# A change to a kernel

A Trainium2 kernel in Tile for eight cores. Each change is traced through the code before it is run; then its result is given, and at the end why.

## The inputs

From the reference program:

~~~python
kernel_name = 'mk_macaron_d1_jaxref_r8_32adeb'
~~~

The reference program's inputs, by name, type and shape, before any split over the cores:

~~~text
L0_attn_x: bfloat16 [16, 256, 128]
L0_attn_Wq: bfloat16 [128, 128]
L0_attn_Wk: bfloat16 [128, 128]
L0_attn_Wv: bfloat16 [128, 128]
L0_attn_Wo: bfloat16 [128, 128]
L0_ffn_Wg: bfloat16 [128, 8]
L0_ffn_W1: bfloat16 [8, 128, 512]
L0_ffn_b1: bfloat16 [8, 512]
L0_ffn_W2: bfloat16 [8, 512, 128]
L0_ffn_b2: bfloat16 [8, 128]
~~~

## The kernel

This version passes the check below.

~~~python
import numpy as np
from concourse import mybir
ALU = mybir.AluOpType
ACTF = mybir.ActivationFunctionType
AX = mybir.AxisListType
F32 = mybir.dt.float32
BF16 = mybir.dt.bfloat16
E, D, F, H, DK, S = 8, 128, 512, 16, 8, 256
SHIFT = 0.25
def input_shard_spec():
    return {"L0_attn_x": (("core_a", "core_b", "hbm"), None, None)}
def _rope_tables():
    pos = np.arange(S, dtype=np.float32)
    rates = np.float32(10000.0) ** (-(2.0 * np.arange(DK // 2, dtype=np.float32)) / DK)
    ang = pos[:, None] * rates[None, :].astype(np.float32)
    pair = (np.arange(D) % DK) // 2
    t = np.stack([np.cos(ang)[:, pair].T, np.sin(ang)[:, pair].T], axis=1)
    return np.ascontiguousarray(t.astype(np.float32))
def kernel(tc, ins, outs):
    nc = tc.nc
    x, out = ins["L0_attn_x"], outs[0]
    rope_d = nc.inline_tensor(_rope_tables(), name="rope_tables")
    km = np.zeros((128, 4), np.float32)
    km[np.arange(128), (np.arange(128) // DK) % 4] = 1.0
    km_d = nc.inline_tensor(km, name="head_rows")
    tie_d = nc.inline_tensor(
        np.broadcast_to(-2e-7 * np.arange(E, dtype=np.float32), (128, 2, E)).copy(), name="tie_order"
    )
    with (
        tc.sbuf_pool(name="const", bufs=1) as cp,
        tc.sbuf_pool(name="work", bufs=2) as wp,
        tc.sbuf_pool(name="hid", bufs=3) as hp,
        tc.psum_pool(name="ps", bufs=2) as pp,
    ):
        xt = [cp.tile([128, 2, D], BF16, name=f"x{s}") for s in range(2)]
        for s in range(2):
            nc.sync.dma_start(out=xt[s][:], in_=x[s].rearrange("(t p) d -> p t d", p=128))
        w1r = cp.tile([128, E, F], BF16, name="w1r")
        w1p = cp.tile([128, E, 4, 128], BF16, name="w1p")
        w2 = cp.tile([128, E, 4, D], BF16, name="w2")
        W1, W2 = ins["L0_ffn_W1"], ins["L0_ffn_W2"]
        wg16 = cp.tile([128, E], BF16, name="wg16")
        nc.scalar.dma_start(out=wg16[:], in_=ins["L0_ffn_Wg"][:, :])
        b1 = cp.tile([1, E * F], BF16, name="b1")
        nc.scalar.dma_start(out=b1[:], in_=ins["L0_ffn_b1"][:, :].flatten().unsqueeze(0))
        for a, b in ((0, 1), (1, 2), (2, 4), (4, 8)):
            nc.sync.dma_start(out=w1r[:, a:b, :], in_=W1[a:b].rearrange("e d f -> d e f"))
        for a, b in ((0, 2), (2, 4), (4, 8)):
            nc.scalar.dma_start(out=w2[:, a:b], in_=W2[a:b].rearrange("e (p c) d -> p e c d", c=4))
        watt = cp.tile([128, 4, 128], BF16, name="watt")
        for i, n in enumerate(("Wq", "Wk", "Wv", "Wo")):
            nc.sync.dma_start(out=watt[:, i, :], in_=ins["L0_attn_" + n][:, :])
        rope = cp.tile([128, 2, S], F32, name="rope")
        nc.sync.dma_start(out=rope[:], in_=rope_d[:, :, :])
        kmask = cp.tile([128, 4], F32, name="kmask")
        nc.sync.dma_start(out=kmask[:], in_=km_d[:, :])
        tie = cp.tile([128, 2, E], F32, name="tie")
        nc.sync.dma_start(out=tie[:], in_=tie_d[:, :, :])
        b2 = cp.tile([E, D], BF16, name="b2")
        nc.sync.dma_start(out=b2[:], in_=ins["L0_ffn_b2"][:, :])
        id32 = cp.tile([128, 128], F32, name="id32")
        idb = cp.tile([128, 128], BF16, name="idb")
        cen = cp.tile([128, 128], BF16, name="cen")
        caus = cp.tile([128, 128], BF16, name="caus")
        brow = cp.tile([1, 128], BF16, name="brow")
        nhalf = cp.tile([128, 2], F32, name="nhalf")
        wg = cp.tile([128, E], F32, name="wg")
        vaug = [cp.tile([128, 2, H, DK + 1], BF16, name=f"vaug{s}") for s in range(2)]
        nc.gpsimd.memset(nhalf[:], -0.5)
        nc.gpsimd.memset(id32[:], 0.0)
        nc.gpsimd.affine_select(out=id32[:], in_=id32[:], compare_op=ALU.not_equal, fill=1.0, base=0,
                                pattern=[[-1, 128]], channel_multiplier=1)
        nc.gpsimd.memset(cen[:], -1.0 / 128)
        nc.gpsimd.affine_select(out=cen[:], in_=cen[:], compare_op=ALU.not_equal, fill=127.0 / 128, base=0,
                                pattern=[[-1, 128]], channel_multiplier=1)
        nc.gpsimd.memset(brow[:], 1.0 / (128 * SHIFT))
        nc.gpsimd.tensor_copy(out=idb[:], in_=id32[:])
        nc.gpsimd.memset(caus[:], 1.0)
        nc.gpsimd.affine_select(out=caus[:], in_=caus[:], compare_op=ALU.is_ge, fill=0.0, base=0,
                                pattern=[[1, 128]], channel_multiplier=-1)
        for s in range(2):
            nc.gpsimd.memset(vaug[s][:], 1.0)
        nc.vector.tensor_copy(out=wg[:], in_=wg16[:])
        def ln_stats(src):
            st = wp.tile([128, 2, 6], F32, tag="st", name="st")
            mv = wp.tile([128, 2, 2], F32, tag="mv", name="mv")
            ve = wp.tile([128, 2], F32, tag="ve", name="ve")
            rs = wp.tile([128, 2], F32, tag="rs", name="rs")
            for t in range(2):
                nc.vector.bn_stats(out=st[:, t, :], in_=src[:, t, :])
            for t in range(2):
                nc.vector.bn_aggr(out=mv[:, t, :], in_=st[:, t, :])
            nc.vector.tensor_scalar(out=ve[:], in0=mv[:, :, 1], scalar1=1e-5, scalar2=None, op0=ALU.add)
            nc.gpsimd.tensor_tensor(out=rs[:], in0=ve[:], in1=nhalf[:], op=ALU.pow)
            return mv, rs
        def normalize(dst, src, mv, rs):
            for t in range(2):
                nc.vector.tensor_scalar(out=dst[:, t, :], in0=src[:, t, :], scalar1=mv[:, t, 0:1],
                                        scalar2=rs[:, t:t + 1], op0=ALU.subtract, op1=ALU.mult)
        def ffn_front(src):
            mv, rs = ln_stats(src)
            xn = wp.tile([128, 2, D], F32, tag="xn32", name="xn32")
            normalize(xn, src, mv, rs)
            tp = pp.tile([128, 2, 128], F32, tag="m", name="tp")
            for t in range(2):
                nc.tensor.transpose(tp[:, t, :], xn[:, t, :], id32[:])
            xT = wp.tile([128, 2, 128], BF16, tag="xT", name="xT")
            nc.scalar.activation(xT[:], tp[:], ACTF.Identity, bias=SHIFT)
            xT32 = wp.tile([128, 2, 128], F32, tag="xT32", name="xT32")
            nc.vector.tensor_copy(out=xT32[:], in_=tp[:])
            lg = pp.tile([128, 2, E], F32, tag="m", name="lg")
            for t in range(2):
                nc.tensor.matmul(lg[:, t, :], lhsT=xT32[:, t, :], rhs=wg[:], start=True, stop=True)
            l = wp.tile([128, 2, E], F32, tag="l", name="l")
            nc.vector.tensor_tensor(out=l[:], in0=lg[:], in1=tie[:], op=ALU.add)
            m8 = wp.tile([128, 2, 8], F32, tag="m8", name="m8")
            for t in range(2):
                nc.vector.max(out=m8[:, t, :], in_=l[:, t, :])
            sg = wp.tile([128, 2, E], F32, tag="sg", name="sg")
            nc.scalar.activation(sg[:], l[:], ACTF.Tanh, scale=0.5)
            nc.vector.tensor_scalar(out=sg[:], in0=sg[:], scalar1=0.25, scalar2=0.25, op0=ALU.mult, op1=ALU.add)
            g = wp.tile([128, 2, E], F32, tag="g", name="g")
            for t in range(2):
                nc.vector.scalar_tensor_tensor(out=g[:, t, :], in0=l[:, t, :], scalar=m8[:, t, 1:2],
                                               in1=sg[:, t, :], op0=ALU.is_ge, op1=ALU.mult)
            gp = pp.tile([E, 2, 128], F32, tag="m", name="gp")
            for t in range(2):
                nc.tensor.transpose(gp[:, t, :], g[:, t, :], id32[:])
            gT = wp.tile([E, 2, 128], BF16, tag="gT", name="gT")
            nc.vector.tensor_copy(out=gT[:], in_=gp[:])
            bp = pp.tile([128, 2, D], F32, tag="m", name="bp")
            for t in range(2):
                nc.tensor.matmul(bp[:, t, :], lhsT=gT[:, t, :], rhs=b2[:], start=True, stop=True)
            acc = wp.tile([128, 2, D], F32, tag="acc", name="acc")
            nc.vector.tensor_tensor(out=acc[:], in0=bp[:], in1=src[:], op=ALU.add)
            return xT, g, acc
        def prep_w1(e):
            ps = pp.tile([128, F], F32, tag="m", name="w1ps")
            nc.tensor.matmul(ps[:], lhsT=cen[:], rhs=w1r[:, e, :], start=True, stop=False)
            nc.tensor.matmul(ps[:], lhsT=brow[:], rhs=b1[:, e * F:(e + 1) * F], start=False, stop=True)
            src = ps[:].rearrange("d (p c) -> d c p", c=4)
            if e % 2 == 0:
                nc.scalar.copy(out=w1p[:, e], in_=src)
            else:
                nc.vector.tensor_copy(out=w1p[:, e], in_=src)
        def ffn_experts(front, dst, prep=False):
            xT, g, acc = front
            for e in range(E):
                if prep:
                    prep_w1(e)
                hps = pp.tile([128, 4, 2 * 128], F32, tag="h", name="hps")
                for c in range(4):
                    nc.tensor.matmul(hps[:, c, :], lhsT=w1p[:, e, c, :], rhs=xT[:], start=True, stop=True)
                h = hp.tile([128, 4, 2, 128], BF16, tag="h", name="h")
                nc.scalar.activation(h[:], hps[:], ACTF.Gelu_apprx_tanh)
                y = pp.tile([128, 2, D], F32, tag="y", name="y")
                for t in range(2):
                    for c in range(4):
                        nc.tensor.matmul(y[:, t, :], lhsT=h[:, c, t, :], rhs=w2[:, e, c, :],
                                         start=(c == 0), stop=(c == 3))
                for t in range(2):
                    o = acc if e < E - 1 else dst
                    nc.vector.scalar_tensor_tensor(out=o[:, t, :], in0=y[:, t, :], scalar=g[:, t, e:e + 1],
                                                   in1=acc[:, t, :], op0=ALU.mult, op1=ALU.add)
        def attn_front(src, s):
            mv, rs = ln_stats(src)
            xn = wp.tile([128, 2, D], BF16, tag="xn16", name="xn16")
            normalize(xn, src, mv, rs)
            tp = pp.tile([128, 2, 128], BF16, tag="m", name="tpb")
            for t in range(2):
                nc.tensor.transpose(tp[:, t, :], xn[:, t, :], idb[:])
            xT = wp.tile([128, 2, 128], BF16, tag="xTa", name="xTa")
            nc.vector.tensor_copy(out=xT[:], in_=tp[:])
            qk = wp.tile([128, 2, S], BF16, tag="qk", name="qk")
            for i in range(2):
                ps = pp.tile([128, 2, S], F32, tag="m", name="qkps")
                nc.tensor.matmul(ps[:, 0, :], lhsT=wT[:, i, :], rhs=xT[:], start=True, stop=True)
                nc.tensor.matmul(ps[:, 1, :], lhsT=wR[:, i, :], rhs=xT[:], start=True, stop=True)
                tmp = wp.tile([128, 2, S], BF16 if False else F32, tag="rt", name="rt")
                nc.vector.tensor_tensor(out=tmp[:], in0=ps[:], in1=rope[:], op=ALU.mult)
                nc.gpsimd.tensor_tensor(out=qk[:, i, :], in0=tmp[:, 0, :], in1=tmp[:, 1, :], op=ALU.add)
            kz = wp.tile([128, 4, S], BF16, tag="kz", name="kz")
            for j in range(4):
                nc.vector.tensor_scalar(out=kz[:, j, :], in0=qk[:, 1, :], scalar1=kmask[:, j:j + 1], scalar2=None,
                                        op0=ALU.mult)
            vp = pp.tile([128, 2, H, DK], F32, tag="m", name="vp")
            for t in range(2):
                nc.tensor.matmul(vp[:, t], lhsT=xT[:, t, :], rhs=wT[:, 2, :], start=True, stop=True)
            nc.vector.tensor_copy(out=vaug[s][:, :, :, 0:DK], in_=vp[:])
            return qk, kz
        def attn_scores(front, s):
            qk, kz = front
            o = pp.tile([128, 2, H, DK + 1], F32, tag="y", name="o")
            for w in range(8):
                j, r0 = w // 2, 2 * (w % 2)
                sp = pp.tile([128, 2, 512], F32, tag="h", name="sp")
                for i in range(2):
                    rows = slice(32 * (r0 + i), 32 * (r0 + i) + 32)
                    nc.tensor.matmul(sp[:, i, 0:256], lhsT=kz[rows, j, 0:128], rhs=qk[rows, 0, 0:256],
                                     start=True, stop=True)
                    nc.tensor.matmul(sp[:, i, 256:384], lhsT=kz[rows, j, 128:256], rhs=qk[rows, 0, 128:256],
                                     start=True, stop=True)
                p = hp.tile([128, 2, 3, 128], BF16, tag="p", name="p")
                nc.scalar.activation(p[:], sp[:, :, 0:384], ACTF.Exp, scale=float(DK) ** -0.5)
                for i in range(2):
                    nc.vector.tensor_tensor(out=p[:, i, 0::2, :], in0=p[:, i, 0::2, :],
                                            in1=caus[:].unsqueeze(1).broadcast_to([128, 2, 128]), op=ALU.mult)
                for i in range(2):
                    h = 4 * (r0 + i) + j
                    nc.tensor.matmul(o[:, 0, h, :], lhsT=p[:, i, 0, :], rhs=vaug[s][:, 0, h, :], start=True, stop=True)
                    nc.tensor.matmul(o[:, 1, h, :], lhsT=p[:, i, 1, :], rhs=vaug[s][:, 0, h, :], start=True, stop=False)
                    nc.tensor.matmul(o[:, 1, h, :], lhsT=p[:, i, 2, :], rhs=vaug[s][:, 1, h, :], start=False, stop=True)
            return o
        def attn_back(o, src):
            rc = wp.tile([128, 2, H], F32, tag="rc", name="rc")
            nc.vector.reciprocal(out=rc[:], in_=o[:, :, :, DK])
            on = wp.tile([128, 2, H, DK], BF16, tag="on", name="on")
            for t in range(2):
                nc.vector.tensor_tensor(out=on[:, t], in0=o[:, t, :, 0:DK],
                                        in1=rc[:, t].unsqueeze(2).broadcast_to([128, H, DK]), op=ALU.mult)
            tp = pp.tile([128, 2, 128], BF16, tag="m", name="otp")
            for t in range(2):
                nc.tensor.transpose(tp[:, t, :], on[:, t].rearrange("p h k -> p (h k)"), idb[:])
            oT = wp.tile([128, 2, 128], BF16, tag="oT", name="oT")
            nc.vector.tensor_copy(out=oT[:], in_=tp[:])
            ps = pp.tile([128, 2, D], F32, tag="m", name="aops")
            for t in range(2):
                nc.tensor.matmul(ps[:, t, :], lhsT=oT[:, t, :], rhs=wT[:, 3, :], start=True, stop=True)
            x2 = wp.tile([128, 2, D], F32, tag="x2", name="x2")
            nc.vector.tensor_tensor(out=x2[:], in0=ps[:], in1=src[:], op=ALU.add)
            return x2
        f1 = [ffn_front(xt[s]) for s in range(2)]
        x1 = [wp.tile([128, 2, D], F32, tag="x1", name=f"x1_{s}") for s in range(2)]
        ffn_experts(f1[0], x1[0], prep=True)
        wT = cp.tile([128, 4, 128], BF16, name="wT")
        wR = cp.tile([128, 2, 128], BF16, name="wR")
        wtp = pp.tile([128, 4, 128], BF16, tag="m", name="wtp")
        for i in range(4):
            nc.tensor.transpose(wtp[:, i, :], watt[:, i, :], idb[:])
        nc.vector.tensor_copy(out=wT[:], in_=wtp[:])
        nc.gpsimd.tensor_scalar(out=wR[:, :, 0::2], in0=wT[:, 0:2, 1::2], scalar1=-1.0, scalar2=None, op0=ALU.mult)
        nc.gpsimd.tensor_copy(out=wR[:, :, 1::2], in_=wT[:, 0:2, 0::2])
        ffn_experts(f1[1], x1[1])
        af = [None, None]
        af[0] = attn_front(x1[0], 0)
        x2 = [None, None]
        o0 = attn_scores(af[0], 0)
        af[1] = attn_front(x1[1], 1)
        x2[0] = attn_back(o0, x1[0])
        o1 = attn_scores(af[1], 1)
        f2 = [None, None]
        f2[0] = ffn_front(x2[0])
        x2[1] = attn_back(o1, x1[1])
        res = cp.tile([128, 2, 2, D], BF16, name="res")
        ffn_experts(f2[0], res[:, 0])
        f2[1] = ffn_front(x2[1])
        ffn_experts(f2[1], res[:, 1])
        every = cp.tile([128, 8, 4 * D], BF16, name="every")
        mine = res[:].rearrange("p s t d -> p (s t d)")
        with tc.collective(replica_groups=[list(range(8))], shared_outs=[every[:]], sems=1) as cc:
            (recv,) = cc.sems
            cc.remote_dma_broadcast_einops(every[:], mine, remote_sem=recv, repeat="R p f -> S p R f")
            cc.wait_inc(recv, 16, acquire=[every[:]])
        nc.sync.dma_start(
            out=out.rearrange("(r s) (t p) d -> p r (s t) d", r=8, p=128),
            in_=every[:].rearrange("p r (q d) -> p r q d", d=D),
        )
~~~

## The check

Each version is built for the chip and then run in the instruction-level simulator with its race detector on. The run must end, and the outputs must be finite and agree with the reference within bounds. A version can fail by a data race, a semaphore race, a deadlock, NaN or inf, wrong values, a read of memory that it has not written, or a refusal by the build. The simulator fills memory that was never written with NaN and refuses most reads of bytes that still belong to an earlier tile. Tile gives a tile its slot at its first write; tiles of one tag take their slots in the order in which the code first writes them, while other ready work may be reordered; a deadlock over slots is found when the kernel is built. The race detector takes semaphore waits and drains, with what follows from them, as order. Queue order serves between TensorE's matmuls and transposes, except in the row-tile case below; on another engine it does not order a compute instruction's write after an earlier compute instruction's read, whatever the distance. It also counts as data races, when nothing orders them, two engines on one PSUM bank and 32-partition quadrant, reads included; two matmuls from different row tiles of one tiling mode into one bank and quadrant; and two Pool instructions in which different Q7 cores both read or both write the same 16 partitions, the cores being counted from each operand's start partition. A wait on an engine's compute instruction covers its earlier compute instructions. Most reads of SBUF or PSUM bytes last written under another tensor's name are refused, padding included.

## Change 1, to the kernel above

~~~diff
--- before.py
+++ after.py
@@ -2,7 +2,6 @@
 from concourse import mybir
 ALU = mybir.AluOpType
 ACTF = mybir.ActivationFunctionType
-AX = mybir.AxisListType
 F32 = mybir.dt.float32
 BF16 = mybir.dt.bfloat16
 E, D, F, H, DK, S = 8, 128, 512, 16, 8, 256
@@ -16,48 +15,70 @@
     pair = (np.arange(D) % DK) // 2
     t = np.stack([np.cos(ang)[:, pair].T, np.sin(ang)[:, pair].T], axis=1)
     return np.ascontiguousarray(t.astype(np.float32))
+class Weave:
+    def __init__(self):
+        self.now, self.tasks = 0, []
+    def add(self, gen, after=0, rate=1.0):
+        self.tasks.append([self.now + after, gen, rate])
+    def tick(self):
+        self.now += 1
+        for t in list(self.tasks):
+            while t[0] <= self.now:
+                try:
+                    t[0] = max(t[0], self.now - 0.99) + t[2] * (next(t[1]) or 0)
+                except StopIteration:
+                    self.tasks.remove(t)
+                    break
+    def run(self, stream):
+        for _ in stream:
+            self.tick()
+    def drain(self):
+        while self.tasks:
+            self.tick()
 def kernel(tc, ins, outs):
     nc = tc.nc
     x, out = ins["L0_attn_x"], outs[0]
     rope_d = nc.inline_tensor(_rope_tables(), name="rope_tables")
     km = np.zeros((128, 4), np.float32)
     km[np.arange(128), (np.arange(128) // DK) % 4] = 1.0
-    km_d = nc.inline_tensor(km, name="head_rows")
-    tie_d = nc.inline_tensor(
-        np.broadcast_to(-2e-7 * np.arange(E, dtype=np.float32), (128, 2, E)).copy(), name="tie_order"
-    )
+    tie = np.broadcast_to(-2e-7 * np.arange(E, dtype=np.float32), (128, E))
+    small_d = nc.inline_tensor(np.concatenate([km, tie], axis=1).astype(np.float32), name="small_tables")
     with (
         tc.sbuf_pool(name="const", bufs=1) as cp,
         tc.sbuf_pool(name="work", bufs=2) as wp,
-        tc.sbuf_pool(name="hid", bufs=3) as hp,
-        tc.psum_pool(name="ps", bufs=2) as pp,
+        tc.sbuf_pool(name="hid", bufs=4) as hp,
+        tc.psum_pool(name="psh", bufs=1) as ph,
+        tc.psum_pool(name="psy", bufs=2) as py,
+        tc.psum_pool(name="psm", bufs=2) as pm,
+        tc.manual_schedule(),
     ):
-        xt = [cp.tile([128, 2, D], BF16, name=f"x{s}") for s in range(2)]
-        for s in range(2):
-            nc.sync.dma_start(out=xt[s][:], in_=x[s].rearrange("(t p) d -> p t d", p=128))
+        xt = cp.tile([128, 4, D], BF16, name="xt")
         w1r = cp.tile([128, E, F], BF16, name="w1r")
+        b1r = cp.tile([1, E * F], BF16, name="b1r")
         w1p = cp.tile([128, E, 4, 128], BF16, name="w1p")
         w2 = cp.tile([128, E, 4, D], BF16, name="w2")
-        W1, W2 = ins["L0_ffn_W1"], ins["L0_ffn_W2"]
         wg16 = cp.tile([128, E], BF16, name="wg16")
+        small = cp.tile([128, 4 + E], F32, name="small")
+        b2 = cp.tile([E, D], BF16, name="b2")
+        watt = cp.tile([128, 4, 128], BF16, name="watt")
+        rope = cp.tile([128, 2, S], F32, name="rope")
+        W1, W2, B1 = ins["L0_ffn_W1"], ins["L0_ffn_W2"], ins["L0_ffn_b1"]
+        def load_w1(q, a, b):
+            q.dma_start(out=w1r[:, a:b, :], in_=W1[a:b].rearrange("e d f -> d e f"))
+        def load_w2(q, a, b):
+            q.dma_start(out=w2[:, a:b], in_=W2[a:b].rearrange("e (p c) d -> p e c d", c=4))
+        xv = x.rearrange("s (t p) d -> p (s t) d", p=128)
+        nc.sync.dma_start(out=xt[:, 0:2], in_=xv[:, 0:2])
         nc.scalar.dma_start(out=wg16[:], in_=ins["L0_ffn_Wg"][:, :])
-        b1 = cp.tile([1, E * F], BF16, name="b1")
-        nc.scalar.dma_start(out=b1[:], in_=ins["L0_ffn_b1"][:, :].flatten().unsqueeze(0))
-        for a, b in ((0, 1), (1, 2), (2, 4), (4, 8)):
-            nc.sync.dma_start(out=w1r[:, a:b, :], in_=W1[a:b].rearrange("e d f -> d e f"))
-        for a, b in ((0, 2), (2, 4), (4, 8)):
-            nc.scalar.dma_start(out=w2[:, a:b], in_=W2[a:b].rearrange("e (p c) d -> p e c d", c=4))
-        watt = cp.tile([128, 4, 128], BF16, name="watt")
-        for i, n in enumerate(("Wq", "Wk", "Wv", "Wo")):
-            nc.sync.dma_start(out=watt[:, i, :], in_=ins["L0_attn_" + n][:, :])
-        rope = cp.tile([128, 2, S], F32, name="rope")
-        nc.sync.dma_start(out=rope[:], in_=rope_d[:, :, :])
-        kmask = cp.tile([128, 4], F32, name="kmask")
-        nc.sync.dma_start(out=kmask[:], in_=km_d[:, :])
-        tie = cp.tile([128, 2, E], F32, name="tie")
-        nc.sync.dma_start(out=tie[:], in_=tie_d[:, :, :])
-        b2 = cp.tile([E, D], BF16, name="b2")
-        nc.sync.dma_start(out=b2[:], in_=ins["L0_ffn_b2"][:, :])
+        nc.gpsimd.dma_start(out=b1r[:], in_=B1[:, :].flatten().unsqueeze(0))
+        load_w1(nc.sync, 0, 1)
+        nc.scalar.dma_start(out=small[:], in_=small_d[:, :])
+        load_w1(nc.sync, 1, 2)
+        load_w2(nc.scalar, 0, 2)
+        load_w1(nc.sync, 2, 4)
+        nc.sync.dma_start(out=xt[:, 2:4], in_=xv[:, 2:4])
+        load_w1(nc.sync, 4, 8)
+        nc.scalar.dma_start(out=b2[:], in_=ins["L0_ffn_b2"][:, :])
         id32 = cp.tile([128, 128], F32, name="id32")
         idb = cp.tile([128, 128], BF16, name="idb")
         cen = cp.tile([128, 128], BF16, name="cen")
@@ -65,6 +86,7 @@
         brow = cp.tile([1, 128], BF16, name="brow")
         nhalf = cp.tile([128, 2], F32, name="nhalf")
         wg = cp.tile([128, E], F32, name="wg")
+        dum = cp.tile([128, 1], F32, name="dum")
         vaug = [cp.tile([128, 2, H, DK + 1], BF16, name=f"vaug{s}") for s in range(2)]
         nc.gpsimd.memset(nhalf[:], -0.5)
         nc.gpsimd.memset(id32[:], 0.0)
@@ -73,127 +95,169 @@
         nc.gpsimd.memset(cen[:], -1.0 / 128)
         nc.gpsimd.affine_select(out=cen[:], in_=cen[:], compare_op=ALU.not_equal, fill=127.0 / 128, base=0,
                                 pattern=[[-1, 128]], channel_multiplier=1)
-        nc.gpsimd.memset(brow[:], 1.0 / (128 * SHIFT))
-        nc.gpsimd.tensor_copy(out=idb[:], in_=id32[:])
-        nc.gpsimd.memset(caus[:], 1.0)
-        nc.gpsimd.affine_select(out=caus[:], in_=caus[:], compare_op=ALU.is_ge, fill=0.0, base=0,
-                                pattern=[[1, 128]], channel_multiplier=-1)
-        for s in range(2):
-            nc.gpsimd.memset(vaug[s][:], 1.0)
-        nc.vector.tensor_copy(out=wg[:], in_=wg16[:])
-        def ln_stats(src):
-            st = wp.tile([128, 2, 6], F32, tag="st", name="st")
-            mv = wp.tile([128, 2, 2], F32, tag="mv", name="mv")
-            ve = wp.tile([128, 2], F32, tag="ve", name="ve")
-            rs = wp.tile([128, 2], F32, tag="rs", name="rs")
-            for t in range(2):
+        nc.vector.memset(brow[:], 1.0 / (128 * SHIFT))
+        nc.vector.memset(dum[:], 0.0)
+        nc.scalar.activation(dum[:], dum[:], ACTF.Gelu_apprx_tanh)
+        def late_constants():
+            nc.gpsimd.tensor_copy(out=idb[:], in_=id32[:])
+            nc.gpsimd.memset(caus[:], 1.0)
+            nc.gpsimd.affine_select(out=caus[:], in_=caus[:], compare_op=ALU.is_ge, fill=0.0, base=0,
+                                    pattern=[[1, 128]], channel_multiplier=-1)
+            for s in range(2):
+                nc.gpsimd.memset(vaug[s][:], 1.0)
+        def ln_stats(src, n):
+            st = wp.tile([128, n, 6], F32, tag="st", name="st")
+            mv = wp.tile([128, n, 2], F32, tag=f"mv{n}", name="mv", bufs=3)
+            ve = wp.tile([128, n], F32, tag=f"ve{n}", name="ve")
+            rs = wp.tile([128, n], F32, tag=f"rs{n}", name="rs", bufs=3)
+            for t in range(n):
                 nc.vector.bn_stats(out=st[:, t, :], in_=src[:, t, :])
-            for t in range(2):
+            for t in range(n):
                 nc.vector.bn_aggr(out=mv[:, t, :], in_=st[:, t, :])
             nc.vector.tensor_scalar(out=ve[:], in0=mv[:, :, 1], scalar1=1e-5, scalar2=None, op0=ALU.add)
-            nc.gpsimd.tensor_tensor(out=rs[:], in0=ve[:], in1=nhalf[:], op=ALU.pow)
+            nc.gpsimd.tensor_tensor(out=rs[:], in0=ve[:], in1=nhalf[:, 0:n], op=ALU.pow)
             return mv, rs
-        def normalize(dst, src, mv, rs):
-            for t in range(2):
+        def normalize(dst, src, mv, rs, n):
+            for t in range(n):
                 nc.vector.tensor_scalar(out=dst[:, t, :], in0=src[:, t, :], scalar1=mv[:, t, 0:1],
                                         scalar2=rs[:, t:t + 1], op0=ALU.subtract, op1=ALU.mult)
-        def ffn_front(src):
-            mv, rs = ln_stats(src)
-            xn = wp.tile([128, 2, D], F32, tag="xn32", name="xn32")
-            normalize(xn, src, mv, rs)
-            tp = pp.tile([128, 2, 128], F32, tag="m", name="tp")
-            for t in range(2):
-                nc.tensor.transpose(tp[:, t, :], xn[:, t, :], id32[:])
-            xT = wp.tile([128, 2, 128], BF16, tag="xT", name="xT")
+        def ffn_front(src, f, evac=None):
+            f["src"] = src[:, 0, :]
+            f["acc"] = wp.tile([128, D], F32, tag="acc", name="acc", bufs=3)
+            mv, rs = ln_stats(src, 1)
+            yield 2
+            xn = wp.tile([128, 1, D], F32, tag="xn32", name="xn32")
+            normalize(xn, src, mv, rs, 1)
+            yield 1
+            tp = pm.tile([128, 128], F32, tag="m", name="tp")
+            nc.tensor.transpose(tp[:], xn[:, 0, :], id32[:])
+            yield 1
+            xT = f["xT"] = wp.tile([128, 128], BF16, tag="xT", name="xT", bufs=3)
             nc.scalar.activation(xT[:], tp[:], ACTF.Identity, bias=SHIFT)
-            xT32 = wp.tile([128, 2, 128], F32, tag="xT32", name="xT32")
+            xT32 = wp.tile([128, 128], F32, tag="xT32", name="xT32")
             nc.vector.tensor_copy(out=xT32[:], in_=tp[:])
-            lg = pp.tile([128, 2, E], F32, tag="m", name="lg")
-            for t in range(2):
-                nc.tensor.matmul(lg[:, t, :], lhsT=xT32[:, t, :], rhs=wg[:], start=True, stop=True)
-            l = wp.tile([128, 2, E], F32, tag="l", name="l")
-            nc.vector.tensor_tensor(out=l[:], in0=lg[:], in1=tie[:], op=ALU.add)
-            m8 = wp.tile([128, 2, 8], F32, tag="m8", name="m8")
-            for t in range(2):
-                nc.vector.max(out=m8[:, t, :], in_=l[:, t, :])
-            sg = wp.tile([128, 2, E], F32, tag="sg", name="sg")
+            yield 1
+            lg = pm.tile([128, E], F32, tag="m", name="lg")
+            nc.tensor.matmul(lg[:], lhsT=xT32[:], rhs=wg[:], start=True, stop=True)
+            yield 1
+            l = wp.tile([128, E], F32, tag="l", name="l")
+            nc.vector.tensor_tensor(out=l[:], in0=lg[:], in1=small[:, 4:4 + E], op=ALU.add)
+            m8 = wp.tile([128, 8], F32, tag="m8", name="m8")
+            nc.vector.max(out=m8[:], in_=l[:])
+            sg = wp.tile([128, E], F32, tag="sg", name="sg")
             nc.scalar.activation(sg[:], l[:], ACTF.Tanh, scale=0.5)
             nc.vector.tensor_scalar(out=sg[:], in0=sg[:], scalar1=0.25, scalar2=0.25, op0=ALU.mult, op1=ALU.add)
-            g = wp.tile([128, 2, E], F32, tag="g", name="g")
-            for t in range(2):
-                nc.vector.scalar_tensor_tensor(out=g[:, t, :], in0=l[:, t, :], scalar=m8[:, t, 1:2],
-                                               in1=sg[:, t, :], op0=ALU.is_ge, op1=ALU.mult)
-            gp = pp.tile([E, 2, 128], F32, tag="m", name="gp")
-            for t in range(2):
-                nc.tensor.transpose(gp[:, t, :], g[:, t, :], id32[:])
-            gT = wp.tile([E, 2, 128], BF16, tag="gT", name="gT")
+            g = f["g"] = wp.tile([128, E], F32, tag="g", name="g", bufs=3)
+            nc.vector.scalar_tensor_tensor(out=g[:], in0=l[:], scalar=m8[:, 1:2],
+                                           in1=sg[:], op0=ALU.is_ge, op1=ALU.mult)
+            yield 1
+            gp = pm.tile([E, 128], F32, tag="m", name="gp")
+            nc.tensor.transpose(gp[:], g[:], id32[:])
+            yield 1
+            gT = wp.tile([E, 128], BF16, tag="gT", name="gT", bufs=3)
             nc.vector.tensor_copy(out=gT[:], in_=gp[:])
-            bp = pp.tile([128, 2, D], F32, tag="m", name="bp")
-            for t in range(2):
-                nc.tensor.matmul(bp[:, t, :], lhsT=gT[:, t, :], rhs=b2[:], start=True, stop=True)
-            acc = wp.tile([128, 2, D], F32, tag="acc", name="acc")
-            nc.vector.tensor_tensor(out=acc[:], in0=bp[:], in1=src[:], op=ALU.add)
-            return xT, g, acc
+            f["gT"] = gT
         def prep_w1(e):
-            ps = pp.tile([128, F], F32, tag="m", name="w1ps")
+            ps = pm.tile([128, F], F32, tag="m", name="w1ps")
             nc.tensor.matmul(ps[:], lhsT=cen[:], rhs=w1r[:, e, :], start=True, stop=False)
-            nc.tensor.matmul(ps[:], lhsT=brow[:], rhs=b1[:, e * F:(e + 1) * F], start=False, stop=True)
+            nc.tensor.matmul(ps[:], lhsT=brow[:], rhs=b1r[:, e * F:(e + 1) * F], start=False, stop=True)
             src = ps[:].rearrange("d (p c) -> d c p", c=4)
-            if e % 2 == 0:
+            if e % 2:
                 nc.scalar.copy(out=w1p[:, e], in_=src)
             else:
                 nc.vector.tensor_copy(out=w1p[:, e], in_=src)
-        def ffn_experts(front, dst, prep=False):
-            xT, g, acc = front
-            for e in range(E):
-                if prep:
-                    prep_w1(e)
-                hps = pp.tile([128, 4, 2 * 128], F32, tag="h", name="hps")
+        nh = [0]
+        def ffn_stream(tiles, look=2, prep=False):
+            units = [(i, e) for i in range(len(tiles)) for e in range(E)]
+            pend = []
+            def finish():
+                i, e, h = pend.pop(0)
+                f, dst = tiles[i]
+                y = py.tile([128, D], F32, tag="y", name="y")
                 for c in range(4):
-                    nc.tensor.matmul(hps[:, c, :], lhsT=w1p[:, e, c, :], rhs=xT[:], start=True, stop=True)
-                h = hp.tile([128, 4, 2, 128], BF16, tag="h", name="h")
+                    nc.tensor.matmul(y[:], lhsT=h[:, c, :], rhs=w2[:, e, c, :], start=(c == 0), stop=(c == 3))
+                o = f["acc"][:] if e < E - 1 else dst
+                nc.vector.scalar_tensor_tensor(out=o, in0=y[:], scalar=f["g"][:, e:e + 1],
+                                               in1=f["acc"][:] if e else f["src"], op0=ALU.mult, op1=ALU.add)
+                if e == E - 4:
+                    f["bp"] = pm.tile([128, D], F32, tag="m", name="bp")
+                    nc.tensor.matmul(f["bp"][:], lhsT=f["gT"][:], rhs=b2[:], start=True, stop=True)
+                if e == E - 3:
+                    nc.vector.tensor_tensor(out=f["acc"][:], in0=f["bp"][:], in1=f["acc"][:], op=ALU.add)
+            for i, e in units:
+                if prep and i == 0 and e + 2 < E:
+                    prep_w1(e + 2)
+                hps = ph.tile([128, 4, 128], F32, tag=f"h{nh[0]}", offset=2048 * (nh[0] % 4), name="hps")
+                nh[0] += 1
+                for c in range(4):
+                    nc.tensor.matmul(hps[:, c, :], lhsT=w1p[:, e, c, :], rhs=tiles[i][0]["xT"][:], start=True, stop=True)
+                h = hp.tile([128, 4, 128], BF16, tag="h", name="h")
                 nc.scalar.activation(h[:], hps[:], ACTF.Gelu_apprx_tanh)
-                y = pp.tile([128, 2, D], F32, tag="y", name="y")
-                for t in range(2):
-                    for c in range(4):
-                        nc.tensor.matmul(y[:, t, :], lhsT=h[:, c, t, :], rhs=w2[:, e, c, :],
-                                         start=(c == 0), stop=(c == 3))
-                for t in range(2):
-                    o = acc if e < E - 1 else dst
-                    nc.vector.scalar_tensor_tensor(out=o[:, t, :], in0=y[:, t, :], scalar=g[:, t, e:e + 1],
-                                                   in1=acc[:, t, :], op0=ALU.mult, op1=ALU.add)
-        def attn_front(src, s):
-            mv, rs = ln_stats(src)
+                pend.append((i, e, h))
+                if len(pend) > look:
+                    finish()
+                yield
+            while pend:
+                finish()
+                yield
+        def attn_front(src, s, f):
+            mv, rs = ln_stats(src, 2)
+            yield 2
             xn = wp.tile([128, 2, D], BF16, tag="xn16", name="xn16")
-            normalize(xn, src, mv, rs)
-            tp = pp.tile([128, 2, 128], BF16, tag="m", name="tpb")
+            normalize(xn, src, mv, rs, 2)
+            yield 1
+            tp = pm.tile([128, 2, 128], BF16, tag="m", name="tpb")
             for t in range(2):
                 nc.tensor.transpose(tp[:, t, :], xn[:, t, :], idb[:])
+            yield 1
             xT = wp.tile([128, 2, 128], BF16, tag="xTa", name="xTa")
             nc.vector.tensor_copy(out=xT[:], in_=tp[:])
-            qk = wp.tile([128, 2, S], BF16, tag="qk", name="qk")
-            for i in range(2):
-                ps = pp.tile([128, 2, S], F32, tag="m", name="qkps")
+            yield 1
+            qk = f["qk"] = wp.tile([128, 2, S], BF16, tag="qk", name="qk")
+            kz = f["kz"] = wp.tile([128, 4, S], BF16, tag="kz", name="kz")
+            for i in (1, 0):
+                ps = pm.tile([128, 2, S], F32, tag="m", name="qkps")
                 nc.tensor.matmul(ps[:, 0, :], lhsT=wT[:, i, :], rhs=xT[:], start=True, stop=True)
                 nc.tensor.matmul(ps[:, 1, :], lhsT=wR[:, i, :], rhs=xT[:], start=True, stop=True)
-                tmp = wp.tile([128, 2, S], BF16 if False else F32, tag="rt", name="rt")
+                yield 1
+                tmp = wp.tile([128, 2, S], F32, tag="rt", name="rt")
                 nc.vector.tensor_tensor(out=tmp[:], in0=ps[:], in1=rope[:], op=ALU.mult)
-                nc.gpsimd.tensor_tensor(out=qk[:, i, :], in0=tmp[:, 0, :], in1=tmp[:, 1, :], op=ALU.add)
-            kz = wp.tile([128, 4, S], BF16, tag="kz", name="kz")
-            for j in range(4):
-                nc.vector.tensor_scalar(out=kz[:, j, :], in0=qk[:, 1, :], scalar1=kmask[:, j:j + 1], scalar2=None,
-                                        op0=ALU.mult)
-            vp = pp.tile([128, 2, H, DK], F32, tag="m", name="vp")
+                if i == 1:
+                    nc.vector.tensor_tensor(out=qk[:, i, :], in0=tmp[:, 0, :], in1=tmp[:, 1, :], op=ALU.add)
+                    for j in range(4):
+                        eng = nc.gpsimd if j % 2 else nc.vector
+                        eng.tensor_scalar(out=kz[:, j, :], in0=qk[:, 1, :], scalar1=small[:, j:j + 1], scalar2=None,
+                                          op0=ALU.mult)
+                else:
+                    nc.vector.tensor_tensor(out=qk[:, i, :], in0=tmp[:, 0, :], in1=tmp[:, 1, :], op=ALU.add)
+                yield 1
+            vp = pm.tile([128, 2, H, DK], F32, tag="m", name="vp")
             for t in range(2):
                 nc.tensor.matmul(vp[:, t], lhsT=xT[:, t, :], rhs=wT[:, 2, :], start=True, stop=True)
+            yield 1
             nc.vector.tensor_copy(out=vaug[s][:, :, :, 0:DK], in_=vp[:])
-            return qk, kz
-        def attn_scores(front, s):
-            qk, kz = front
-            o = pp.tile([128, 2, H, DK + 1], F32, tag="y", name="o")
-            for w in range(8):
+            f["ready"] = True
+        nw = [0]
+        def attn_scores(fronts):
+            waves = [(s, f, w) for s, f in fronts for w in range(8)]
+            pend = []
+            def finish():
+                s, f, j, r0, p = pend.pop(0)
+                o = f["o"]
+                for i in range(2):
+                    h = 4 * (r0 + i) + j
+                    nc.tensor.matmul(o[:, 0, h, :], lhsT=p[:, i, 0, :], rhs=vaug[s][:, 0, h, :], start=True, stop=True)
+                    nc.tensor.matmul(o[:, 1, h, :], lhsT=p[:, i, 1, :], rhs=vaug[s][:, 0, h, :], start=True, stop=False)
+                    nc.tensor.matmul(o[:, 1, h, :], lhsT=p[:, i, 2, :], rhs=vaug[s][:, 1, h, :], start=False, stop=True)
+            for s, f, w in waves:
+                if w == 0:
+                    while "ready" not in f:
+                        yield
+                    f["o"] = py.tile([128, 2, H, DK + 1], F32, tag="y", name="o")
+                qk, kz = f["qk"], f["kz"]
                 j, r0 = w // 2, 2 * (w % 2)
-                sp = pp.tile([128, 2, 512], F32, tag="h", name="sp")
+                sp = ph.tile([128, 2, 512], F32, tag=f"w{nw[0]}", offset=4096 * (nw[0] % 2), name="sp")
+                nw[0] += 1
                 for i in range(2):
                     rows = slice(32 * (r0 + i), 32 * (r0 + i) + 32)
                     nc.tensor.matmul(sp[:, i, 0:256], lhsT=kz[rows, j, 0:128], rhs=qk[rows, 0, 0:256],
@@ -202,61 +266,98 @@
                                      start=True, stop=True)
                 p = hp.tile([128, 2, 3, 128], BF16, tag="p", name="p")
                 nc.scalar.activation(p[:], sp[:, :, 0:384], ACTF.Exp, scale=float(DK) ** -0.5)
-                for i in range(2):
-                    nc.vector.tensor_tensor(out=p[:, i, 0::2, :], in0=p[:, i, 0::2, :],
-                                            in1=caus[:].unsqueeze(1).broadcast_to([128, 2, 128]), op=ALU.mult)
-                for i in range(2):
-                    h = 4 * (r0 + i) + j
-                    nc.tensor.matmul(o[:, 0, h, :], lhsT=p[:, i, 0, :], rhs=vaug[s][:, 0, h, :], start=True, stop=True)
-                    nc.tensor.matmul(o[:, 1, h, :], lhsT=p[:, i, 1, :], rhs=vaug[s][:, 0, h, :], start=True, stop=False)
-                    nc.tensor.matmul(o[:, 1, h, :], lhsT=p[:, i, 2, :], rhs=vaug[s][:, 1, h, :], start=False, stop=True)
-            return o
-        def attn_back(o, src):
+                nc.vector.tensor_tensor(out=p[:, :, 0::2, :], in0=p[:, :, 0::2, :],
+                                        in1=caus[:].unsqueeze(1).unsqueeze(1).broadcast_to([128, 2, 2, 128]),
+                                        op=ALU.mult)
+                pend.append((s, f, j, r0, p))
+                if len(pend) > 1:
+                    finish()
+                yield
+            while pend:
+                finish()
+                yield
+        def attn_back(f, src, x2):
+            o = f["o"]
             rc = wp.tile([128, 2, H], F32, tag="rc", name="rc")
             nc.vector.reciprocal(out=rc[:], in_=o[:, :, :, DK])
             on = wp.tile([128, 2, H, DK], BF16, tag="on", name="on")
             for t in range(2):
                 nc.vector.tensor_tensor(out=on[:, t], in0=o[:, t, :, 0:DK],
                                         in1=rc[:, t].unsqueeze(2).broadcast_to([128, H, DK]), op=ALU.mult)
-            tp = pp.tile([128, 2, 128], BF16, tag="m", name="otp")
+            yield 1
+            tp = pm.tile([128, 2, 128], BF16, tag="m", name="otp")
             for t in range(2):
                 nc.tensor.transpose(tp[:, t, :], on[:, t].rearrange("p h k -> p (h k)"), idb[:])
+            yield 1
             oT = wp.tile([128, 2, 128], BF16, tag="oT", name="oT")
             nc.vector.tensor_copy(out=oT[:], in_=tp[:])
-            ps = pp.tile([128, 2, D], F32, tag="m", name="aops")
+            yield 1
+            ps = pm.tile([128, 2, D], F32, tag="m", name="aops")
             for t in range(2):
                 nc.tensor.matmul(ps[:, t, :], lhsT=oT[:, t, :], rhs=wT[:, 3, :], start=True, stop=True)
-            x2 = wp.tile([128, 2, D], F32, tag="x2", name="x2")
+            yield 1
             nc.vector.tensor_tensor(out=x2[:], in0=ps[:], in1=src[:], op=ALU.add)
-            return x2
-        f1 = [ffn_front(xt[s]) for s in range(2)]
-        x1 = [wp.tile([128, 2, D], F32, tag="x1", name=f"x1_{s}") for s in range(2)]
-        ffn_experts(f1[0], x1[0], prep=True)
         wT = cp.tile([128, 4, 128], BF16, name="wT")
         wR = cp.tile([128, 2, 128], BF16, name="wR")
-        wtp = pp.tile([128, 4, 128], BF16, tag="m", name="wtp")
-        for i in range(4):
-            nc.tensor.transpose(wtp[:, i, :], watt[:, i, :], idb[:])
-        nc.vector.tensor_copy(out=wT[:], in_=wtp[:])
-        nc.gpsimd.tensor_scalar(out=wR[:, :, 0::2], in0=wT[:, 0:2, 1::2], scalar1=-1.0, scalar2=None, op0=ALU.mult)
-        nc.gpsimd.tensor_copy(out=wR[:, :, 1::2], in_=wT[:, 0:2, 0::2])
-        ffn_experts(f1[1], x1[1])
-        af = [None, None]
-        af[0] = attn_front(x1[0], 0)
-        x2 = [None, None]
-        o0 = attn_scores(af[0], 0)
-        af[1] = attn_front(x1[1], 1)
-        x2[0] = attn_back(o0, x1[0])
-        o1 = attn_scores(af[1], 1)
-        f2 = [None, None]
-        f2[0] = ffn_front(x2[0])
-        x2[1] = attn_back(o1, x1[1])
-        res = cp.tile([128, 2, 2, D], BF16, name="res")
-        ffn_experts(f2[0], res[:, 0])
-        f2[1] = ffn_front(x2[1])
-        ffn_experts(f2[1], res[:, 1])
+        def weights_task():
+            wtp = pm.tile([128, 4, 128], BF16, tag="m", name="wtp")
+            for i in range(4):
+                nc.tensor.transpose(wtp[:, i, :], watt[:, i, :], idb[:])
+            yield 1
+            nc.vector.tensor_copy(out=wT[:], in_=wtp[:])
+            nc.gpsimd.tensor_scalar(out=wR[:, :, 0::2], in0=wT[:, 0:2, 1::2], scalar1=-1.0, scalar2=None, op0=ALU.mult)
+            nc.gpsimd.tensor_copy(out=wR[:, :, 1::2], in_=wT[:, 0:2, 0::2])
+        wv = Weave()
+        nc.vector.tensor_copy(out=wg[:], in_=wg16[:])
+        f1 = [{} for _ in range(4)]
+        x1 = [cp.tile([128, 2, D], F32, name=f"x1_{s}") for s in range(2)]
+        x2 = [cp.tile([128, 2, D], F32, name=f"x2_{s}") for s in range(2)]
+        res = cp.tile([128, 4, D], BF16, name="res")
+        def first():
+            g0 = ffn_front(xt[:, 0:1, :], f1[0])
+            next(g0); next(g0)
+            prep_w1(0)
+            next(g0); next(g0)
+            prep_w1(1)
+            load_w2(nc.scalar, 2, 4)
+            return g0
+        g0 = first()
+        late_constants()
+        load_w2(nc.gpsimd, 4, 8)
+        for i, n in enumerate(("Wq", "Wk", "Wv", "Wo")):
+            nc.sync.dma_start(out=watt[:, i, :], in_=ins["L0_attn_" + n][:, :])
+        nc.sync.dma_start(out=rope[:], in_=rope_d[:, :, :])
+        wv.add(g0, 1)
+        wv.add(ffn_front(xt[:, 1:2, :], f1[1]), 1)
+        wv.add(ffn_front(xt[:, 2:3, :], f1[2]), 9)
+        wv.add(ffn_front(xt[:, 3:4, :], f1[3]), 13)
+        wv.add(weights_task(), 11)
+        af = [{}, {}]
+        wv.add(attn_front(x1[0], 0, af[0]), 19)
+        wv.run(ffn_stream([(f1[t], x1[t // 2][:, t % 2, :]) for t in range(4)], prep=True))
+        f2 = [{} for _ in range(4)]
+        wv.add(attn_front(x1[1], 1, af[1]), 0, 0.5)
+        def seq_back(s, waits):
+            yield from attn_back(af[s], x1[s], x2[s])
+            yield 1
+            wv.add(ffn_front(x2[s][:, 0:1, :], f2[2 * s]), waits[0], 1 - 0.5 * (s == 0))
+            wv.add(ffn_front(x2[s][:, 1:2, :], f2[2 * s + 1]), waits[1], 1 - 0.5 * (s == 0))
+        def scores():
+            st = attn_scores([(0, af[0]), (1, af[1])])
+            n = 0
+            for _ in st:
+                n += 1
+                if n == 9:
+                    wv.add(seq_back(0, (0, 1)), 1, 0.5)
+                yield
+        wv.run(scores())
+        wv.add(seq_back(1, (1, 3)), 0)
+        while "g" not in f2[0]:
+            wv.tick()
+        wv.run(ffn_stream([(f2[t], res[:, t, :]) for t in range(4)]))
+        wv.drain()
         every = cp.tile([128, 8, 4 * D], BF16, name="every")
-        mine = res[:].rearrange("p s t d -> p (s t d)")
+        mine = res[:].rearrange("p q d -> p (q d)")
         with tc.collective(replica_groups=[list(range(8))], shared_outs=[every[:]], sems=1) as cc:
             (recv,) = cc.sems
             cc.remote_dma_broadcast_einops(every[:], mine, remote_sem=recv, repeat="R p f -> S p R f")
~~~

### Trace

1. The hunks in order.
 - `Weave`: a tick loop that interleaves generators.
 - Tables: `km` and `tie` become one [128, 12] `small`.
 - Pools: `psh` has explicit offsets, `psy` and `psm` have two buffers each, `hid` has four, and `tc.manual_schedule()` is added.
 - Loads: `xt` becomes [128, 4, D], and the queues are rearranged.
 - Constants: `brow` and `dum` move to VectorE; `late_constants` holds `idb`, `caus`, `vaug`.
 - `ffn_front` handles one 128-row tile per generator, with `acc`, `xT`, `g`, `gT` at bufs=3.
 - `ffn_stream` runs two units behind, with `bp` at e=4 and its add at e=5.
 - `attn_front`, `attn_scores`, `attn_back` become generators; some adds move from Pool to VectorE.
 - Driver: tasks with start ticks and rates; `res` becomes [128, 4, D].

2. Tables and loads. `small[:, 0:4]` is the head mask and `small[:, 4:12]` the tie row; one DMA writes all 12 columns, and both readers use those columns. `xv` gives q = 2s+t; `xt[:, 0:2]` and `xt[:, 2:4]` cover all four tiles. W1 ranges 0-1, 1-2, 2-4, 4-8 and W2 ranges 0-2, 2-4, 4-8 cover all experts before the code that reads them. `dum` is set before its activation.

3. PSUM space. `hps` is 4·128·4 = 2048 bytes at offsets 0, 2048, 4096, 6144. `sp` is 4096 bytes at 0 or 4096. That is 4 banks, plus 2 for `y`/`o` (`o` is 2·16·9·4 = 1152 bytes) and 2 for `m` (largest: 2·256·4 = 2048). Total 8 of 8.

4. Do reused offsets under new tags race? Unit 0 and unit 4 share offset 0. `hps` of unit 0 is read by Gelu before unit 4 writes. The ordering does not need Tile to track explicit offsets across tags: unit 0's `y` matmuls, in step 3, wait for `h`, which that Gelu writes, and under `tc.manual_schedule()` unit 4's `hps` matmuls come behind them on TensorE. Waves: w even has r0=0 at offset 0, w odd has r0=2 at offset 4096, and i selects the bank within the tile. Each bank therefore always sees the same row tile, and eight waves per sequence keep the parity. Both row tiles of one wave land in different banks, so the Trainium skill's PSUM rule on row tiles is not broken. Exp reads columns 0:384, all written.

5. First trips. `first()` runs ln, normalize, `prep_w1(0)`, `tp`, `xT`, `prep_w1(1)`, so f1[0] has `xT` before unit 0. Stream step k is followed by tick k. g0: `lg` tick 1, `g` tick 2, `gp` 3, `gT` 4. Unit 0 is finished at step 3, after `g`; `bp` at step 7, after `gT`. `prep_w1(e + 2)` at steps 1-6 covers experts 2-7, each before its use.

6. Middle trips. Front 1 starts at tick 1: `tp` 4, `xT` 5, `lg` 6, `g` 7, `gp` 8, `gT` 9; unit 8 needs `xT` at step 9. Front 2 (start 9): `xT` 13, `g` 15, `gT` 17; needed at 17, 19, 23. Front 3 (start 13): `xT` 17, `g` 19, `gT` 21; needed at 25, 27, 31. `attn_front(x1[0])` starts at tick 19; unit 15, the last writer of `x1[0]`, is finished at step 18. No read comes before its writer.

7. Slots of tag `m` in that phase: is a third tile ever live? Step 2: `lg` plus prep. Step 5: `tp` plus prep. Step 7: `lg` plus `bp`. Tick 12: `wtp` plus `tp`. Step 15: `lg` plus `bp`. Tick 16: `gp` plus `tp`. Step 23: `tpb` plus `bp`. The maximum is two.

8. Scores. The stream yields 34 times, so now=34. The second `attn_front` at rate 0.5 runs ticks 35-40; wave 8 needs it at step 9, after tick 42. At step 9 `finish` completes wave 7, so `o` of sequence 0 is whole when `seq_back(0)` starts at tick 43. `x2[0]` is written at tick 45, both fronts are added at 46, and `f2[0]["g"]` exists at tick 50. The scores yield 17 times: now=51. Tag `m` in ticks 47-51: A `tp` 48, A `lg` and B `tp` 49, A `gp` and B `lg` 50, B `gp` 51; two at most.

9. Last stream. Step k now follows tick 50+k. `seq_back(1)`: `on` 52, `otp` 53, `oT` 54, `aops` 55, `x2` 56, fronts added at 57 with starts 58 and 60. `o` of sequence 1 is released at tick 52, before the first `y` at step 3. Front 2: `tp` 61, `lg` 63, `g` 64, `gp` 65, `gT` 66. Front 3: `tp` 63, `xT` 64, `lg` 65, `g` 66. Both are in time for steps 17 and 25.

10. Tick 65 leaves `gp` of front 2 and `lg` of front 3 live. Step 15, next, finishes unit 12 (tile 1, e=4) and issues `bp`: a third `m` tile over two slots. Does this lock? The `bp` matmul on TensorE waits for the read of `gp` by `nc.vector.tensor_copy(out=gT[:], in_=gp[:])` in tick 66. Ahead of that copy on VectorE stands step 15's `scalar_tensor_tensor`, whose `y` matmuls precede `bp` on TensorE; `gp`'s transpose precedes it too. Nothing ahead of the copy needs `bp`, so with per-engine order the wait is met and there is no cycle. Only a scheduler that places instructions strictly in one global order would stick; that line is left out.

11. Other slots. `h`: three pending of four. `p`: two of four. `y`: read at once. `acc`, `xT`, `g`, `gT` at bufs=3: the fourth tile follows the last read of the first (`xT` at tick 17 against step 8, `g` at 19 against step 10). In the last stream `g` of front 3, tick 66, needs the slot three back, that of f2[0], whose last read is unit 7's finish at step 10, tick 60.

12. Values. `acc` starts from `src` at e=0, takes `bp` once after e=5, and e=7 writes `dst`: the same sum. `res` keeps order (s t), as the output rearrangement wants. The moved adds and the Pool `kz` multiplies use SBUF only. The 4-D causal multiply has three free dims, with matching shapes [128, 2, 2, 128].

13. Forecast: no wrong value or unwritten read appears. The riskiest new access is `bp` at step 15 of the last stream, closed by the `gT` copy that depends only on earlier TensorE work. A build-time slot deadlock there, or trouble with the explicit offsets, is the remaining risk; a pass is more likely.

Verdict before the run: it passes the check (chance of passing: 69 in 100).

### Result

The version passed the check.

## Why change 1 passed

A near version read memory that it had not written, or went out of bounds:

~~~text
concourse.bass_interp.WorkerFailure: Worker process crashed during simulation: 1 (exit code 1), 2 (exit code 1), 3 (exit code 1), 4 (exit code 1), 5 (exit code 1), 6 (exit code 1), 7 (exit code 1), 8 (exit code 1)
Worker 1 raised RuntimeError: Attempt to read data for sbuf tensor acc_461 (id: 80) accessed memory that's potentially conflicting with
- acc_165 (line 126, id: 33)
(The other workers' errors are in this exception's `raised`, and on stderr.)
~~~

From that version to this one (the hunks that bear on the fault; 6 others are left out):

~~~diff
--- before.py
+++ after.py
@@ -155,13 +155,7 @@
             nc.tensor.transpose(gp[:], g[:], id32[:])
             yield 1
-            gT = wp.tile([E, 128], BF16, tag="gT", name="gT")
+            gT = wp.tile([E, 128], BF16, tag="gT", name="gT", bufs=3)
             nc.vector.tensor_copy(out=gT[:], in_=gp[:])
-            yield 1
-            bp = pm.tile([128, D], F32, tag="m", name="bp")
-            nc.tensor.matmul(bp[:], lhsT=gT[:], rhs=b2[:], start=True, stop=True)
-            yield 1
-            acc = f["acc"]
-            nc.vector.tensor_tensor(out=acc[:], in0=bp[:], in1=acc[:], op=ALU.add)
-            f["done"] = True
+            f["gT"] = gT
         def prep_w1(e):
             ps = pm.tile([128, F], F32, tag="m", name="w1ps")
@@ -186,4 +180,9 @@
                 nc.vector.scalar_tensor_tensor(out=o, in0=y[:], scalar=f["g"][:, e:e + 1],
                                                in1=f["acc"][:] if e else f["src"], op0=ALU.mult, op1=ALU.add)
+                if e == E - 4:
+                    f["bp"] = pm.tile([128, D], F32, tag="m", name="bp")
+                    nc.tensor.matmul(f["bp"][:], lhsT=f["gT"][:], rhs=b2[:], start=True, stop=True)
+                if e == E - 3:
+                    nc.vector.tensor_tensor(out=f["acc"][:], in0=f["bp"][:], in1=f["acc"][:], op=ALU.add)
             for i, e in units:
                 if prep and i == 0 and e + 2 < E:
~~~

The easiest break is `acc`. Its first write is the `e == 0` `scalar_tensor_tensor` in `finish()`, which takes `f["src"]` as `in1`. Every later line that uses `acc` reads it: `e` of 1 to 6 and the bias add also write it, and `e == 7` writes `dst`. The passing code keeps the bias add behind that write in one place: `if e == E - 3:` stands in `finish()`, so it is issued five units after `e == 0` of the same tile, whatever the task ticks are.

The near version put `nc.vector.tensor_tensor(out=acc[:], in0=bp[:], in1=acc[:], op=ALU.add)` at the end of `ffn_front`, timed by ticks alone. The start ticks printed for the passing code, which no hunk shown changes, give `ffn_front` of `f1[3]` its `gT` at tick 21, so the add came at tick 23. Unit 24, which first writes that `acc`, is finished at step 27. With bufs=3 this fourth tile takes the first tile's slot, so the add read the old tile's bytes.

The message refuses a read for `acc_461` over `acc_165`. The pair is likely this fourth and first tile; the message does not name the instruction. The deciding rule, that most reads of SBUF or PSUM bytes last written under another tensor's name are refused, comes from the check and the message.

The move also puts `bp` at `e == E - 4`, after `gT` in every tile.

On a chip. No chip run of this version is shown, and a pass in the simulator leaves that open.

The trace in hindsight. Step 12 decided it: "`acc` starts from `src` at e=0, takes `bp` once after e=5". It treats that order as arithmetic, and step 11 checks `acc` only for slot reuse, so the first-write hazard was closed without being named as the risk.

One detail of step 1 is false: it says that `dum` moves to VectorE, but the diff adds `dum` as a new tile; nothing later rests on it. The recount agrees: units finish at step u+3, `x2[0]` at tick 45, the scores yield 17 times, and tick 65 does leave `gp` and `lg` live when step 15 issues `bp`.

Steps 4 and 10 rested on left-out lines, the tracking of explicit offsets across tags and the scheduler's order. The result settles it for this build and simulator run; it did not stop the version.

To carry over. When generators are interleaved by ticks and one of them updates an accumulator in place, compare the tick of that update with the step of the accumulator's first write for every tile, the later tiles of a rotating tag above all.
